# A change to a kernel

A Trainium2 kernel in raw Bass. Each change is traced through the code before it is run; then its result is given, and at the end why.

## The inputs

From the reference program:

~~~python
kernel_name = 'mk_decoder_preln_d2_seqx_r8_9af73f'
~~~

The reference program's inputs, by name, type and shape:

~~~text
x: float32 [64, 64, 128]
ctx_768: float32 [64, 64, 96]
L0_attn_W_in: float32 [512, 128]
L0_attn_conv_w: float32 [256, 1, 4]
L0_attn_conv_b: float32 [256]
L0_attn_W_x: float32 [40, 256]
L0_attn_W_dt: float32 [256, 8]
L0_attn_b_dt: float32 [256]
L0_attn_A_log: float32 [256, 16]
L0_attn_D: float32 [256]
L0_attn_W_out: float32 [128, 256]
L0_xattn_Wq: float32 [128, 128]
L0_xattn_bq: float32 [128]
L0_xattn_Wk: float32 [96, 128]
L0_xattn_bk: float32 [128]
L0_xattn_Wv: float32 [96, 128]
L0_xattn_bv: float32 [128]
L0_xattn_Wo: float32 [128, 128]
L0_xattn_bo: float32 [128]
L0_ffn_Wg: float32 [128, 8]
L0_ffn_W1: float32 [8, 128, 512]
L0_ffn_b1: float32 [8, 512]
L0_ffn_W2: float32 [8, 512, 128]
L0_ffn_b2: float32 [8, 128]
L1_attn_in_proj_weight: float32 [384, 128]
L1_attn_in_proj_bias: float32 [384]
L1_attn_out_proj_weight: float32 [128, 128]
L1_attn_out_proj_bias: float32 [128]
L1_xattn_Wq: float32 [128, 128]
L1_xattn_bq: float32 [128]
L1_xattn_Wk: float32 [96, 128]
L1_xattn_bk: float32 [128]
L1_xattn_Wv: float32 [96, 128]
L1_xattn_bv: float32 [128]
L1_xattn_Wo: float32 [128, 128]
L1_xattn_bo: float32 [128]
L1_ffn_router_w: float32 [8, 128]
L1_ffn_gate_w: float32 [8, 128, 256]
L1_ffn_gate_b: float32 [8, 256]
L1_ffn_up_w: float32 [8, 128, 256]
L1_ffn_up_b: float32 [8, 256]
L1_ffn_down_w: float32 [8, 256, 128]
L1_ffn_down_b: float32 [8, 128]
~~~

## The kernel

This version passes the check below. Parts that the changes do not touch are left out, as marked.

~~~python
import numpy as np
from contextlib import ExitStack
import concourse.bass as bass
from concourse import mybir
BATCH, SEQ, D, DC = 64, 64, 128, 96
TOKENS = BATCH * SEQ
P = 128
GROUP = 512
TILES = GROUP // P
GROUPS = TOKENS // GROUP
EXPERTS = 8
HEADS, HD = 16, 8
LN_EPS = 1e-5
F32 = mybir.dt.float32
BF16 = mybir.dt.bfloat16
I32 = mybir.dt.int32
ALU = mybir.AluOpType
ACT = mybir.ActivationFunctionType
AX = mybir.AxisListType
class Count:
    def __init__(self, sem, base=0):
        self.sem, self.base, self.n = sem, base, 0
    def at(self, n):
        return self.base + n
    def __call__(self, ins):
        ins.then_inc(self.sem, 1)
        self.n += 1
        return ins
def linker(eng, count):
    def link(ins):
        count(ins)
        eng.wait_ge(count.sem, count.at(count.n))
        return ins
    return link
def bc(ap, axis, n):
    ap = ap.unsqueeze(axis)
    shape = list(ap.shape)
    shape[axis] = n
    return ap.broadcast_to(shape)
def rows(dram, g):
    return dram.rearrange("(n p) d -> p n d", p=P)[:, bass.ds(g * TILES, TILES), :]
class Memory:
    def __init__(self, nc, ctx, prefix):
        self.nc, self.ctx, self.prefix = nc, ctx, prefix
        self.sems = []
    def sb(self, name, shape, dt=F32):
        return self.ctx.enter_context(self.nc.sbuf_tensor(f"{self.prefix}_{name}", shape, dt))
    def ps(self, name, shape):
        return self.ctx.enter_context(self.nc.psum_tensor(f"{self.prefix}_{name}", shape, F32))
    def sem(self, name):
        self.sems.append(self.nc.alloc_semaphore(name=f"{self.prefix}_{name}"))
        return self.sems[-1]
    def clear(self):
        self.nc.clear_and_free_semaphores(self.sems)
        self.nc.all_engine_barrier()
class LayerNorm:
    LINKS = 3
# ... lines 58 to 77 left out
def layer_norm_apply(v, x, ln, xn):
    for t in range(TILES):
        ins = v.tensor_scalar(xn[:, t, :], x[:, t, :], ln.mean[:, t:t + 1], ln.rstd[:, t:t + 1],
                              ALU.subtract, ALU.mult)
    return ins
def reach(eng, sem, value):
    if not (isinstance(value, int) and value <= 0):
        eng.wait_ge(sem, value)
def everything(t):
    return t[tuple(slice(None) for _ in t.shape)]
def sequence_rows(dram, half, g, n):
    return dram.rearrange("(s t u) d -> u s t d", u=2, t=BATCH // 2)[half, :, bass.ds(g * TILES, n * TILES), :]
def attention_phase(nc, pre, w, src, dst, ctxT, self_attn=False, guarded=False):
    CLAMP = 10000.0
    C = D if self_attn else DC
    UNITS = 8
    SLOTS = 2 * UNITS
    STEPS = GROUPS // 2
    KEYS = SEQ
    LAG = 2
    SCALE = float(HD) ** -0.5
    HALF = P // 2
    with ExitStack() as ctx:
        m = Memory(nc, ctx, pre)
        ctx.callback(m.clear)
        wq = m.sb("wq", [D, P])
# ... lines 104 to 147 left out
        o_used, rden_done = m.sem("o_used"), m.sem("rden_done")
        ot_psum, ot_ready, y_psum, y_done = m.sem("ot_psum"), m.sem("ot_ready"), m.sem("y_psum"), m.sem("y_done")
        x_out, chain, guard, nan_added = m.sem("x_out"), m.sem("chain"), m.sem("guard"), m.sem("nan_added")
        flag_psum = m.sem("flag_psum")
        block = ctx.enter_context(nc.Block())
        NW = 12
# ... lines 154 to 163 left out
        def two_groups(eng, step):
            step(0, True, False)
            with eng.Fori(1, STEPS - 1) as i:
                step(i, False, False)
            step(STEPS - 1, False, True)
        def at_most(count):
            return min(count, GROUPS) if isinstance(count, int) else count
        def xg(g):
            return x[:, bass.ds(g * TILES, TILES), :]
        loads = [(ident, "ident"), (wq, pre + "_wq"), (wk, pre + "_wk"), (wv, pre + "_wv"), (wo, pre + "_wo"),
                 (bq, pre + "_bq"), (bk, pre + "_bk"), (mask, "mask"), (quarter, "quarter")]
        if guarded:
            loads += [(wv_all, pre + "_wv_all"), (bv_col, pre + "_bv_col")]
        @block.sync
        def _(sp):
            def load(g, n, sem):
                if self_attn:
                    for half in range(2):
                        sp.dma_start(x[half * HALF:(half + 1) * HALF, g * TILES:(g + n) * TILES, :],
                                     sequence_rows(src, half, g, n)).then_inc(sem, 16)
                else:
                    sp.dma_start(x[:, g * TILES:(g + n) * TILES, :],
                                 src.rearrange("(n p) d -> p n d", p=P)[:, g * TILES:(g + n) * TILES, :]
                                 ).then_inc(sem, 16)
            load(0, 1, x_first)
            if not self_attn:
                sp.dma_start(kv[:, :], ctxT).then_inc(kv_in, 16)
            for buf, name in loads[0::2]:
                sp.dma_start(everything(buf), w[name]).then_inc(w_in, 16)
            load(1, GROUPS - 1, x_rest)
            def store(g):
                sp.wait_ge(y_done, g + 1)
                if self_attn:
                    for half in range(2):
                        sp.dma_start(sequence_rows(dst, half, g, 1),
                                     x[half * HALF:(half + 1) * HALF, bass.ds(g * TILES, TILES), :]
                                     ).then_inc(x_out, 16)
                else:
                    sp.dma_start(rows(dst, g), xg(g)).then_inc(x_out, 16)
            sp.wait_ge(x_first, 16 * (2 if self_attn else 1))
            sp.wait_ge(x_rest, 16 * (2 if self_attn else 1))
            with sp.Fori(0, GROUPS) as g:
                store(g)
            sp.wait_ge(x_out, 16 * GROUPS * (2 if self_attn else 1))
        @block.gpsimd
        def _(pool):
            pool.memset(ln.minus_half[:, :], -0.5).then_inc(consts, 1)
            pool.memset(everything(v1), 1.0).then_inc(consts, 1)
            if guarded:
                pool.memset(ones[:, :], 1.0).then_inc(consts, 1)
                pool.memset(nan_sum[:, :], 0.0).then_inc(consts, 1)
            pool.wait_ge(consts, 4 if guarded else 2)
            def rstd(g):
                pool.wait_ge(var_ready, g + 1)
                pool.tensor_tensor(ln.rstd[:, :], ln.var_eps[:, :], ln.minus_half[:, :],
                                   ALU.pow).then_inc(rstd_ready, 1)
            def add_bias(g):
                pool.wait_ge(xn_ready, g + 1)
                pool.tensor_tensor(xg(g), xg(g), bc(bo[:, :], 1, TILES), ALU.add).then_inc(xb_ready, 1)
            def nan_sums(g, par):
                pool.wait_ge(q_ready, g + 1)
                pool.tensor_tensor(nan_sum[:, :], nan_sum[:, :], qT[:, par, 0, :], ALU.add).then_inc(nan_added, 1)
                pool.wait_ge(nan_added, 2 * g + 1)
                pool.wait_ge(k_ready, g + 1)
                pool.tensor_tensor(nan_sum[:, :], nan_sum[:, :], kT[:, par, 0, :], ALU.add).then_inc(nan_added, 1)
                pool.wait_ge(nan_added, 2 * g + 2)
            rstd(0)
            pool.wait_ge(w_in, 16 * NW)
            rstd(1)
            add_bias(0)
            if guarded:
                nan_sums(0, 0)
            def step(i, first, last):
                for s in range(SLOTS):
                    c, u = 2 * i + s // UNITS, s % UNITS
                    if guarded and u == 5 and not (last and s >= UNITS):
                        nan_sums(c + 1, 1 - s // UNITS)
                    if u == 5 and not last:
                        rstd(c + 2)
                    if u == 6 and not (last and s >= UNITS):
                        add_bias(c + 1)
            two_groups(pool, step)
        @block.vector
        def _(v):
# ... lines 248 to 254 left out
            def normal(g):
                reach(v, xT_psum, g)
                v.wait_ge(rstd_ready, g + 1)
                layer_norm_apply(v, xg(g), ln, xn).then_inc(xn_ready, 1)
                v.wait_ge(xn_ready, g + 1)
# ... lines 260 to 314 left out
            def residual(g):
                v.wait_ge(xb_ready, g + 1)
                v.wait_ge(y_psum, g + 1)
                v.tensor_tensor(xg(g), pM[:, 1, :].rearrange("p (t d) -> p t d", d=D), xg(g),
                                ALU.add).then_inc(y_done, 1)
            layer_norm(1, link)
            normal(1)
# ... lines 322 to 326 left out
            LINKS = ln.LINKS
# ... lines 328 to 351 left out
            else:
# ... lines 353 to 365 left out
                for g in range(GROUPS):
                    v.wait_ge(y_psum, g + 1)
                    v.wait_ge(xb_ready, g + 1)
                    v.tensor_tensor(xg(g), pM[:, g % 2, :].rearrange("p (t d) -> p t d", d=D), xg(g),
                                    ALU.add).then_inc(y_done, 1)
        @block.scalar
        def _(act):
            for buf, name in loads[1::2]:
                act.dma_start(everything(buf), w[name]).then_inc(w_in, 16)
            for half in range(2):
                act.dma_start(bv[half * HALF:(half + 1) * HALF, :],
                              w[pre + "_bv"][half].partition_broadcast(HALF)).then_inc(w_in, 16)
            act.dma_start(bo[:, :], w[pre + "_bo"].partition_broadcast(P)).then_inc(w_in, 16)
            act.wait_ge(w_in, 16 * NW)
            act.wait_ge(setup, 1)
# ... lines 381 to 386 left out
            def copy_kv(g):
                if not self_attn:
                    act.wait_ge(kv_in, 16)
                    reach(act, v_psum, g)
                    act.activation(kvg[:, :], kv[:, bass.ds(g * GROUP, GROUP)], ACT.Identity).then_inc(kvg_ready, 1)
            def copy_k(g, par):
                act.wait_ge(k_psum, g + 1)
# ... lines 394 to 409 left out
            def exponent(n, s):
                act.wait_ge(s_used, n + 1)
                act.activation(s_sb[:, s % 4, :], s_sb[:, s % 4, :], ACT.Exp).then_inc(exp_done, 1)
            def copy_pt(n, s):
                act.wait_ge(pt_psum, n + 1)
                reach(act, pv_psum, n - 1)
                act.activation(pt_sb[:, s % 2, :], pPT[:, :], ACT.Identity).then_inc(pt_ready, 1)
            def copy_po(n, s):
                act.wait_ge(pv_psum, n + 1)
                reach(act, o_psum, n - 1)
                act.activation(ot_sb[:, s % 2, :], pOT[:, :], ACT.Identity).then_inc(po_ready, 1)
            def copy_oT(g):
                act.wait_ge(ot_psum, g + 1)
                if guarded:
                    out = oT[:, bass.ds(g * GROUP, GROUP)]
                else:
                    reach(act, y_psum, g)
# ... lines 427 to 457 left out
            N = GROUPS * UNITS
# ... lines 459 to 465 left out
        def _(pe):
# ... lines 467 to 474 left out
            def project_k(g):
# ... lines 476 to 481 left out
                else:
                    reach(pe, y_done, g - 2)
                    reach(pe, v_ready, g)
                pe.matmul(pM[:, 1, :], wk[:, :], (xnT if self_attn else kvg)[:, :],
                          start=True, stop=True).then_inc(k_psum, 1)
            def project_q(g):
                pe.wait_ge(xnT_ready, g + 1)
                pe.matmul(pM[:, 0, :], wq[:, :], xnT[:, :], start=True, stop=True).then_inc(q_psum, 1)
# ... lines 490 to 542 left out
            def project_o(g):
                pe.wait_ge(ot_ready, g + 1)
                pe.wait_ge(v_ready, at_most(g + 3))
                if isinstance(g, int) and g == GROUPS - 1:
                    pe.wait_ge(y_done, g)
                for t in range(TILES):
                    ins = pe.matmul(pM[:, 1, t * P:(t + 1) * P], oT[:, t * P:(t + 1) * P], wo[:, :],
# ... lines 550 to 590 left out
            N = GROUPS * UNITS
# ... lines 592 to 603 left out
            else:
# ... lines 605 to 609 left out
                for g in range(GROUPS):
                    reach(pe, y_done, g - 1)
                    for t in range(TILES):
                        t0 = g * GROUP + t * P
# ... lines 614 to 616 left out
def mamba_phase(nc, pre, w, src, dst):
    N = 16
    RANK = 8
    TAPS = 4
    EXP_AND_LN = "natural_log_exp_and_others"
    PAD = TAPS - 1
    SEQS = GROUP // SEQ
    SLOTS = 2 * N
    STEPS = GROUPS // 2
    XD = 2 * N + RANK
    AHEAD = 3
    with ExitStack() as ctx:
        m = Memory(nc, ctx, pre)
        ctx.callback(m.clear)
        ident = m.sb("ident", [P, P])
# ... lines 632 to 684 left out
        NW = 11
        def two_groups(eng, step):
            step(0, True, False)
            with eng.Fori(1, STEPS - 1) as i:
                step(i, False, False)
            step(STEPS - 1, False, True)
        def at_most(count):
            return min(count, GROUPS) if isinstance(count, int) else count
        def xg(g):
            return x[:, bass.ds(g * TILES, TILES), :]
        @block.sync
        def _(sp):
            def load(g, n, sem):
                sp.dma_start(x[:, g * TILES:(g + n) * TILES, :],
                             src.rearrange("(n p) d -> p n d", p=P)[:, g * TILES:(g + n) * TILES, :]
                             ).then_inc(sem, 16)
            load(0, 1, x_first)
            for buf, name in ((ident, "ident"), (w_in_t, "w_in_t"), (conv_b, "conv_b"), (w_x, "w_x"),
                              (w_dt, "w_dt"), (b_dt, "b_dt"), (a_neg, "a_log"), (d_skip, "d_skip"),
                              (w_out_t, "w_out_t"), (sel, "sel")):
                sp.dma_start(everything(buf), w[name if name == "ident" else f"{pre}_{name}"]).then_inc(w_in, 16)
            sp.dma_start(conv_w[:, :, :, :], w[pre + "_conv_w"].partition_broadcast(P)).then_inc(w_in, 16)
            load(1, GROUPS - 1, x_rest)
            sp.wait_ge(x_first, 16)
            sp.wait_ge(x_rest, 16)
            with sp.Fori(0, GROUPS) as g:
                sp.wait_ge(o_done, g + 1)
                sp.dma_start(rows(dst, g), xg(g)).then_inc(x_out, 16)
            sp.wait_ge(x_out, 16 * GROUPS)
        @block.gpsimd
        def _(pool):
            pool.memset(ln.minus_half[:, :], -0.5).then_inc(consts, 1)
            pool.memset(dA[:, :, :, :, 0:1], 0.0).then_inc(consts, 1)
            pool.memset(xnT[:, :, 0:PAD], 0.0).then_inc(consts, 1)
            pool.wait_ge(consts, 3)
            def rstd(g):
                pool.wait_ge(var_ready, g + 1)
                pool.tensor_tensor(ln.rstd[:, :], ln.var_eps[:, :], ln.minus_half[:, :],
                                   ALU.pow).then_inc(rstd_ready, 1)
            def soft_fix(g):
                pool.wait_ge(ln_ready, g + 1)
                pool.wait_ge(err_ready, g + 1)
                pool.tensor_tensor(lnv[:, :, :], lnv[:, :, :], e1[:, :, :], ALU.subtract).then_inc(fix_ready, 1)
            def times_b(k, s):
                pool.wait_ge(b_ready, k + 1)
                reach(pool, scan_done, k - 3)
                pool.tensor_tensor(dbx[:, s % 4, :, :], u[:, s // N, :, :], bc(b_sb[:, s % 4, :], 1, 2),
                                   ALU.mult).then_inc(dbx_ready, 1)
            rstd(0)
            rstd(1)
            soft_fix(0)
            def step(i, first, last):
                for s in range(SLOTS):
                    c, n = 2 * i + s // N, s % N
                    if n == 0:
                        pool.wait_ge(u_ready, c + 1)
                    times_b(i * SLOTS + s, s)
                    if n == 14 and not last:
                        rstd(c + 2)
                    if n == 14 and not (last and s >= N):
                        soft_fix(c + 1)
            two_groups(pool, step)
# ... lines 747 to 750 left out
            def layer_norm(g, link):
                if isinstance(g, int) and g == 1:
                    v.wait_ge(x_rest, 16)
                layer_norm_stats(v, link, xg(g), ln)
                v.tensor_tensor(ln.var_eps[:, :], ln.m2[:, :], ln.dm2[:, :], ALU.add).then_inc(var_ready, 1)
            def normalised(g):
                reach(v, xT_psum, g)
                v.wait_ge(rstd_ready, g + 1)
                layer_norm_apply(v, xg(g), ln, xn).then_inc(xn_ready, 1)
                v.wait_ge(xn_ready, g + 1)
            def split_rest(g, par):
                v.wait_ge(hi_ready, g + 1)
                v.tensor_tensor(rest[32:64, :], pM[0:32, 0, :], split[0:32, par, :],
                                ALU.subtract).then_inc(rest_ready, 1)
            def split_last(g, par):
                v.wait_ge(mid_ready, g + 1)
                v.tensor_tensor(split[64:96, par, :], rest[32:64, :], split[32:64, par, :],
                                ALU.subtract).then_inc(split_ready, 1)
            def rounding_of_1p(g):
                v.wait_ge(soft_link, 2 * g + 2)
                v.scalar_tensor_tensor(e1[:, :, :], e1p[:, :, :], -1.0, e1[:, :, :], ALU.add,
                                       ALU.subtract).then_inc(err_ready, 1)
            def make_dt(g, par):
                reach(v, da_ready, (g - 1) * N)
                v.wait_ge(fix_ready, g + 1)
                v.wait_ge(relu_ready, g + 1)
                v.tensor_tensor(dt[:, par, :, :], lnv[:, :, :], relu[:, :, :], ALU.add).then_inc(dt_ready, 1)
            def make_u(g, par):
                v.wait_ge(dt_ready, g + 1)
                v.wait_ge(xs_ready, g + 1)
                reach(v, dbx_ready, (g - 1) * N)
                v.tensor_tensor(u[:, par, :, :], dt[:, par, :, :], xs[:, par, :, :], ALU.mult).then_inc(u_ready, 1)
# ... lines 783 to 803 left out
            def gate(g, par):
                v.wait_ge(y_used, g + 1)
                v.wait_ge(zg_ready, g + 1)
                reach(v, o_psum, g)
                v.tensor_tensor(y_gated[:, :, :], y_skip[:, :, :], z_gate[:, :, :], ALU.mult).then_inc(y_ready, 1)
            def residual(g):
                v.wait_ge(o_psum, g + 1)
                v.tensor_tensor(xg(g), pM[:, 1, :].rearrange("p (t d) -> p t d", d=D), xg(g),
                                ALU.add).then_inc(o_done, 1)
# ... lines 813 to 875 left out
            def copy_z(g, half):
                reach(act, zg_ready, g)
                act.wait_ge(z_psum, 2 * g + half + 1)
                act.activation(z[:, half, :], pM[:, 1 - half, :], ACT.Identity).then_inc(z_ready, 1)
            def silu_z(g):
                act.wait_ge(z_ready, 2 * g + 2)
                reach(act, y_ready, g)
                act.activation(z_gate[:, :, :], z[:, :, :], ACT.Silu).then_inc(zg_ready, 1)
# ... lines 884 to 895 left out
            def split_second(g, par):
                act.wait_ge(rest_ready, g + 1)
                act.activation(split[32:64, par, :], rest[32:64, :], ACT.Identity).then_inc(mid_ready, 1)
# ... lines 899 to 909 left out
            def logarithm(g):
                act.wait_ge(soft_link, 2 * g + 2)
                act.activation(lnv[:, :, :], e1p[:, :, :], ACT.Ln).then_inc(ln_ready, 1)
# ... lines 913 to 919 left out
            def copy_b(k, s):
                act.wait_ge(b_psum, k + 1)
                reach(act, dbx_ready, k - 3)
                act.activation(b_sb[:, s % 4, :], pB[:, s % 2, :], ACT.Identity).then_inc(b_ready, 1)
# ... lines 924 to 959 left out
        def _(pe):
# ... lines 961 to 967 left out
            def project_z(g, half):
                pe.wait_ge(relu_ready, g + 1)
                pe.matmul(pM[:, 1 - half, :].rearrange("p (b t) -> p b t", t=SEQ), w_in_t[:, 2 + half, :],
                          xnT[:, :, PAD:PAD + SEQ], start=True, stop=True).then_inc(z_psum, 1)
# ... lines 972 to 991 left out
            def send_b(k, s):
                reach(pe, b_ready, k - 1)
                pe.matmul(pB[:, s % 2, :], sel_bf[:, s % N, :], split[:, s // N, :], start=True,
                          stop=True).then_inc(b_psum, 1)
            def send_c(k, s):
                reach(pe, hc_ready, k - 1)
                pe.matmul(pC[:, s % 2, :], sel_bf[:, N + s % N, :], split[:, s // N, :], start=True,
                          stop=True).then_inc(c_psum, 1)
# ... lines 1000 to 1034 left out
                    if n == N - AHEAD and not (last and half == 1):
                        pe.wait_ge(split_ready, c + 2)
                    if not (last and s >= SLOTS - AHEAD):
                        send_b(k + AHEAD, (s + AHEAD) % SLOTS)
                    if not (first and s < 1):
                        send_c(k - 1, (s - 1) % SLOTS)
                    if not (first and s < 3):
                        add_state(k - 3, (s - 3) % SLOTS, c if n >= 3 else c - 1)
                    if not (last and half == 1):
                        if n == 0:
                            turn_x(c + 1)
                        if n in (2, 3):
                            project_x(c + 1, 0, (0, 1) if n == 2 else (2, 3))
                        if n in (4, 5):
                            project_x(c + 1, 1, (0, 1) if n == 4 else (2, 3))
                        if n == 7:
                            project_bcdt(c + 1, 1 - half)
                        if n == 10:
                            project_dt(c + 1)
                        if n == 13:
                            project_z(c + 1, 0)
                            project_z(c + 1, 1)
                    if n == 8 and not (first and half == 0):
                        project_out(c - 1)
            two_groups(pe, step)
            K = GROUPS * N
            send_c(K - 1, SLOTS - 1)
            for k in range(K - 3, K):
                add_state(k, k % SLOTS, GROUPS - 1)
            project_out(GROUPS - 1)
BLOCK = 256
SUBS = BLOCK // P
BLOCKS = 2 * TOKENS // BLOCK + EXPERTS - 1
CAP = TOKENS + BLOCK
ROW = D + 4
FAR = float(2 ** 20)
def sparse_ffn_phase(nc, pre, w, src, dst, gated):
    HC = 2 if gated else 4
    MM = 4
    E = EXPERTS
    W1, W2 = MM * P, HC * D
    WCAT = W1 + W2 + MM + D
    TPG = TILES * E
    XBUFS, WBUFS = 8, 5
    LANES = GROUPS * TILES
    slots = nc.dram_tensor(f"{pre}_slots", (E * CAP + BLOCK, ROW), F32).ap()
    answers = nc.dram_tensor(f"{pre}_answers", (2 * TOKENS, D), F32).ap()
    with ExitStack() as ctx:
        m = Memory(nc, ctx, pre)
        ctx.callback(m.clear)
        ident = m.sb("ident", [P, P])
        tri = m.sb("tri", [P, P])
        tri_bf = m.sb("tri_bf", [P, P], BF16)
        ones_bf = m.sb("ones_bf", [P, P], BF16)
        wr = m.sb("wr", [D, E])
        rev = m.sb("rev", [P, E])
        region = m.sb("region", [P, E])
        ids = m.sb("ids", [P, GROUPS, 2, TILES], I32)
        plan = m.sb("plan", [1, 16 + E * E + BLOCKS])
        x = m.sb("x", [P, GROUPS * TILES, D])
        stats = m.sb("stats", [P, LANES, 6])
        ln_sum, mean, diff, m2, dm2, var_eps, rstd, minus_half = (
            m.sb(k, [P, LANES]) for k in ("ln_sum", "mean", "diff", "m2", "dm2", "var_eps", "rstd", "minus_half"))
        line = m.sb("line", [P, GROUPS, 2, TILES, ROW])
        pad = m.sb("pad", [P, SUBS, ROW])
        xnT = m.sb("xnT", [D, 2, GROUP])
        lgs = m.sb("lgs", [P, GROUPS, TILES, E])
        max2 = m.sb("max2", [P, GROUPS, TILES])
        max1, kmax1, kmax2 = (m.sb(f"r1_{i}", [P, TILES]) for i in range(3))
        key1, l2, key2, full = (m.sb(f"r8_{i}", [P, TILES, E]) for i in range(4))
        oh = m.sb("oh", [P, 2, TILES, E])
        both = m.sb("both", [P, 2, TILES, E], BF16)
        tile_sum = m.sb("tile_sum", [P, E])
        carry = m.sb("carry", [P, GROUPS + 1, E])
        carry_bf = m.sb("carry_bf", [P, 2, E], BF16)
        at = m.sb("at", [P, 2, TILES, E])
        at_sum = m.sb("at_sum", [P, 2, TILES])
        pos = m.sb("pos", [P, GROUPS, 2, TILES], I32)
        count = m.sb("count", [1, E])
        tail = m.sb("tail", [1, E], I32)
        over = m.sb("over", [1, E, 16])
        nblk = m.sb("nblk", [1, E])
        upto = m.sb("upto", [1, E, E])
        incl = m.sb("incl", [1, E])
        past = m.sb("past", [1, BLOCKS, E])
        which = m.sb("which", [1, BLOCKS])
        before = m.sb("before", [1, BLOCKS])
        table = m.sb("table", [1, 2, BLOCKS], I32)
        weight = m.sb("weight", [P, GROUPS * TILES, 2])
        e2 = m.sb("e2", [P, GROUPS * TILES])
        ex = m.sb("ex", [P, GROUPS * TILES, E]) if gated else None
        zsum = m.sb("zsum", [P, GROUPS * TILES])
        wbuf = m.sb("wbuf", [P, WBUFS, WCAT])
        xblk = m.sb("xblk", [P, XBUFS, SUBS, ROW])
        xT = m.sb("xT", [D, 2, BLOCK])
        hT = m.sb("hT", [P, 2, HC, BLOCK])
        sg = m.sb("sg", [P, 2, HC, BLOCK]) if gated else None
        yblk = m.sb("yblk", [P, XBUFS, SUBS, D])
        ya = m.sb("ya", [P, GROUPS * TILES, 2, D])
        bank = m.ps("bank", [P, 8, GROUP])
        T0, L0, R0 = 0, 2, 4
        H0, Y0, X0 = 0, 4, 6
        consts_in, x_first, x_rest = m.sem("consts_in"), m.sem("x_first"), m.sem("x_rest")
        consts, bf_ready, ids_done = m.sem("consts"), m.sem("bf_ready"), m.sem("ids_done")
        var_ready, rstd_ready, xn_ready = m.sem("var_ready"), m.sem("rstd_ready"), m.sem("xn_ready")
        xT_psum, xnT_ready, twin_ready = m.sem("xT_psum"), m.sem("xnT_ready"), m.sem("twin_ready")
        lg_psum, both_ready, rank_psum, pos_ready = (m.sem("lg_psum"), m.sem("both_ready"), m.sem("rank_psum"),
                                                     m.sem("pos_ready"))
        chain, scattered, pads_in = m.sem("chain"), m.sem("scattered"), m.sem("pads_in")
        count_psum, tail_ready, table_ready = m.sem("count_psum"), m.sem("tail_ready"), m.sem("table_ready")
        exp_ready = m.sem("exp_ready")
        wblk_in = [m.sem(f"wblk_in{i}") for i in range(WBUFS)]
        xblk_in = [m.sem(f"xblk_in{i}") for i in range(XBUFS)]
        y_out = [m.sem(f"y_out{i}") for i in range(XBUFS)]
        bT_psum, bT_ready, h_psum, act_done = (m.sem("bT_psum"), m.sem("bT_ready"), m.sem("h_psum"),
                                               m.sem("act_done"))
        gated_done, y_psum, y_done = m.sem("gated_done"), m.sem("y_psum"), m.sem("y_done")
        ya_in = [m.sem(f"ya_in{i}") for i in range(GROUPS)]
        sum_done, x_out = m.sem("sum_done"), m.sem("x_out")
        block = ctx.enter_context(nc.Block())
        func = ACT.Silu if gated else ACT.Gelu_apprx_tanh
        NW = 7
        def ring_uses(i, n):
            return (BLOCKS - i + n - 1) // n
        @block.sync
        def _(sp):
            def load(g, n, sem):
                sp.dma_start(x[:, g * TILES:(g + n) * TILES, :],
                             src.rearrange("(n p) d -> p n d", p=P)[:, g * TILES:(g + n) * TILES, :]
                             ).then_inc(sem, 16)
            load(0, 1, x_first)
            for buf, name in ((ident, "ident"), (wr, pre + "_wr"), (rev, "rev"), (tri, "tri"), (region, "region"),
                              (ids, "ids"), (plan, "plan")):
                sp.dma_start(everything(buf), w[name]).then_inc(consts_in, 16)
            load(1, GROUPS - 1, x_rest)
            sp.wait_ge(consts, 3)
            sp.dma_start(slots[E * CAP:E * CAP + BLOCK, :].rearrange("(p s) c -> p s c", s=SUBS),
                         pad[:, :, :]).then_inc(pads_in, 16)
            sp.wait_ge(tail_ready, 1)
            for e in range(E):
                t = sp.value_load(tail[0:1, e:e + 1], min_val=0, max_val=E * CAP - BLOCK)
                sp.dma_start(slots[bass.ds(t, BLOCK), :].rearrange("(p s) c -> p s c", s=SUBS),
                             pad[:, :, :]).then_inc(pads_in, 16)
            sp.wait_ge(table_ready, 1)
            for j in range(BLOCKS):
                e = sp.value_load(table[0:1, 1, j:j + 1], min_val=0, max_val=E - 1)
                r = sp.value_load(table[0:1, 0, j:j + 1], min_val=0, max_val=E * CAP // P)
                if j == 0:
                    sp.wait_ge(pads_in, 16 * (E + 1))
                    sp.wait_ge(scattered, 16 * 2 * GROUPS * TILES)
                if j >= XBUFS:
                    sp.wait_ge(y_out[j % XBUFS], 16 * SUBS * (j // XBUFS))
                sp.dma_start(xblk[:, j % XBUFS, :, :],
                             slots.rearrange("(s p) c -> p s c", p=P)[:, bass.ds(r, SUBS), :]
                             ).then_inc(xblk_in[j % XBUFS], 16)
                if j >= WBUFS:
                    sp.wait_ge(y_done, j - WBUFS + 1)
                sp.dma_start(wbuf[:, j % WBUFS, :],
                             w[pre + "_wcat"].rearrange("e p c -> p e c")[:, bass.ds(e, 1), :].rearrange(
                                 "p e c -> p (e c)")).then_inc(wblk_in[j % WBUFS], 16)
            for i in range(XBUFS):
                sp.wait_ge(y_out[i], 16 * SUBS * ring_uses(i, XBUFS))
            for g in range(GROUPS):
                sp.dma_start(ya[:, g * TILES:(g + 1) * TILES, :, :],
                             answers.rearrange("(n p k) d -> p n k d", p=P, k=2)[:, g * TILES:(g + 1) * TILES, :, :]
                             ).then_inc(ya_in[g], 16)
            for g in range(GROUPS):
                sp.wait_ge(sum_done, g + 1)
                sp.dma_start(dst.rearrange("(n p) d -> p n d", p=P)[:, g * TILES:(g + 1) * TILES, :],
                             x[:, g * TILES:(g + 1) * TILES, :]).then_inc(x_out, 16)
            sp.wait_ge(x_out, 16 * GROUPS)
        @block.gpsimd
        def _(pool):
            pool.memset(minus_half[:, :], -0.5).then_inc(consts, 1)
            pool.memset(pad[:, :, 0:D], 0.0).then_inc(consts, 1)
            pool.memset(pad[:, :, D:ROW].bitcast(I32), 2 * TOKENS).then_inc(consts, 1)
            pool.memset(ones_bf[:, :], 1.0).then_inc(consts, 1)
            pool.memset(line[:, :, :, :, D:ROW], 0.0).then_inc(consts, 1)
            pool.memset(carry[:, 0, :], 0.0).then_inc(consts, 1)
            pool.wait_ge(consts, 6)
            for part, (lo, hi) in enumerate(((0, TILES), (TILES, LANES))):
                pool.wait_ge(var_ready, part + 1)
                pool.tensor_tensor(rstd[:, lo:hi], var_eps[:, lo:hi], minus_half[:, lo:hi],
                                   ALU.pow).then_inc(rstd_ready, 1)
            pool.wait_ge(consts_in, 16 * NW)
            pool.tensor_copy(line[:, :, :, :, D:D + 1].bitcast(I32).rearrange("p g k t o -> p g k (t o)"),
                             ids[:, :, :, :]).then_inc(ids_done, 1)
            pool.wait_ge(ids_done, 1)
            for g in range(GROUPS):
                pool.wait_ge(pos_ready, g + 1)
                pool.wait_ge(xn_ready, g + 1)
                for k in range(2):
                    if k == 1:
                        pool.wait_ge(twin_ready, g + 1)
                    for t in range(TILES):
                        pool.indirect_dma_start(slots, bass.IndirectOffsetOnAxis(pos[:, g, k, t:t + 1], 0),
                                                line[:, g, k, t, :], None, bounds_check=E * CAP - 1,
                                                oob_is_err=False).then_inc(scattered, 16)
            for j in range(BLOCKS):
                pool.wait_ge(y_done, j + 1)
                for s in range(SUBS):
                    pool.indirect_dma_start(
                        answers, bass.IndirectOffsetOnAxis(xblk[:, j % XBUFS, s, D:D + 1].bitcast(I32), 0),
                        yblk[:, j % XBUFS, s, :], None, bounds_check=2 * TOKENS - 1,
                        oob_is_err=False).then_inc(y_out[j % XBUFS], 16)
        @block.vector
        def _(v):
            link = linker(v, Count(chain, 0))
            def layer_norm(lo, hi):
                for n in range(lo, hi):
                    ins = v.bn_stats(stats[:, n, :], x[:, n, :])
                link(ins)
                v.tensor_tensor(ln_sum[:, lo:hi], stats[:, lo:hi, 1], stats[:, lo:hi, 4], ALU.add)
                v.tensor_tensor(diff[:, lo:hi], stats[:, lo:hi, 1], stats[:, lo:hi, 4], ALU.subtract)
                link(v.tensor_tensor(m2[:, lo:hi], stats[:, lo:hi, 2], stats[:, lo:hi, 5], ALU.add))
                v.tensor_scalar(mean[:, lo:hi], ln_sum[:, lo:hi], 0.5, None, ALU.mult)
                v.tensor_scalar(m2[:, lo:hi], m2[:, lo:hi], 1.0 / D, LN_EPS, ALU.mult, ALU.add)
                link(v.scalar_tensor_tensor(dm2[:, lo:hi], diff[:, lo:hi], 0.25, diff[:, lo:hi], ALU.mult, ALU.mult))
                v.tensor_tensor(var_eps[:, lo:hi], m2[:, lo:hi], dm2[:, lo:hi], ALU.add).then_inc(var_ready, 1)
            def normal(g):
                v.wait_ge(rstd_ready, 1 if g == 0 else 2)
                for t in range(TILES):
                    n = g * TILES + t
                    ins = v.tensor_scalar(line[:, g, 0, t, 0:D], x[:, n, :], mean[:, n:n + 1], rstd[:, n:n + 1],
                                          ALU.subtract, ALU.mult)
                ins.then_inc(xn_ready, 1)
            def choose(g):
                v.wait_ge(lg_psum, g + 1)
                lg = bank[:, L0 + g % 2, 0:TPG].rearrange("p (t e) -> p t e", e=E)
                revt = bc(rev[:, :], 1, TILES)
                oh1, oh2 = oh[:, 0, :, :], oh[:, 1, :, :]
                link(v.tensor_reduce(max1[:, :], lg, AX.X, ALU.max))
                link(v.tensor_tensor(lgs[:, g, :, :], lg, bc(max1[:, :], 2, E), ALU.subtract))
                link(v.scalar_tensor_tensor(key1[:, :, :], lgs[:, g, :, :], 0.0, revt, ALU.is_ge, ALU.mult))
                link(v.tensor_reduce(kmax1[:, :], key1[:, :, :], AX.X, ALU.max))
                link(v.tensor_tensor(oh1, key1[:, :, :], bc(kmax1[:, :], 2, E), ALU.is_equal))
                link(v.scalar_tensor_tensor(l2[:, :, :], oh1, -3e38, lgs[:, g, :, :], ALU.mult, ALU.add))
                link(v.tensor_reduce(max2[:, g, :], l2[:, :, :], AX.X, ALU.max))
                link(v.tensor_tensor(key2[:, :, :], l2[:, :, :], bc(max2[:, g, :], 2, E), ALU.is_equal))
                link(v.tensor_tensor(key2[:, :, :], key2[:, :, :], revt, ALU.mult))
                link(v.tensor_reduce(kmax2[:, :], key2[:, :, :], AX.X, ALU.max))
                link(v.tensor_tensor(oh2, key2[:, :, :], bc(kmax2[:, :], 2, E), ALU.is_equal))
                if g >= 2:
                    v.wait_ge(rank_psum, g - 1)
                v.tensor_copy(carry_bf[:, g % 2, :], carry[:, g, :])
                v.tensor_tensor(both[:, g % 2, :, :], oh1, oh2, ALU.add).then_inc(both_ready, 1)
                v.wait_ge(both_ready, g + 1)
                link(v.tensor_reduce(tile_sum[:, :], both[:, g % 2, :, :].rearrange("p t e -> p e t"), AX.X,
                                     ALU.add))
                link(v.tensor_tensor(carry[:, g + 1, :], carry[:, g, :], tile_sum[:, :], ALU.add))
            def place(g):
                v.wait_ge(rank_psum, g + 1)
                rank = bank[:, R0 + g % 2, 0:TPG].rearrange("p (t e) -> p t e", e=E)
                link(v.tensor_tensor(full[:, :, :], rank, bc(region[:, :], 1, TILES), ALU.add))
                link(v.tensor_tensor(at[:, :, :, :], oh[:, :, :, :], bc(full[:, :, :], 1, 2), ALU.mult))
                link(v.tensor_reduce(at_sum[:, :, :], at[:, :, :, :], AX.X, ALU.add))
                v.tensor_scalar(pos[:, g, :, :], at_sum[:, :, :], FAR, None, ALU.add).then_inc(pos_ready, 1)
            v.wait_ge(x_first, 16)
            layer_norm(0, TILES)
            v.wait_ge(consts, 6)
            v.wait_ge(consts_in, 16 * NW)
            v.tensor_copy(tri_bf[:, :], tri[:, :]).then_inc(bf_ready, 1)
            normal(0)
            v.wait_ge(x_rest, 16)
            layer_norm(TILES, LANES)
            for g in range(GROUPS):
                if g + 1 < GROUPS and g > 0:
                    normal(g + 1)
                choose(g)
                if g == 0:
                    normal(1)
                place(g)
            v.wait_ge(count_psum, 1)
            link(v.tensor_copy(count[:, :], bank[0:1, R0, 256:256 + E]))
            v.scalar_tensor_tensor(tail[:, :], region[0:1, :], FAR, count[:, :], ALU.add,
                                   ALU.add).then_inc(tail_ready, 1)
            link(v.tensor_tensor(over[:, :, :], bc(count[:, :], 2, 16), bc(plan[0:1, 0:16], 1, E), ALU.is_gt))
            link(v.tensor_reduce(nblk[:, :], over[:, :, :], AX.X, ALU.add))
            link(v.tensor_tensor(upto[:, :, :], plan[0:1, 16:16 + E * E].rearrange("p (a b) -> p a b", b=E),
                                 bc(nblk[:, :], 1, E), ALU.mult))
            link(v.tensor_reduce(incl[:, :], upto[:, :, :], AX.X, ALU.add))
            turn = plan[0:1, 16 + E * E:16 + E * E + BLOCKS]
            link(v.tensor_tensor(past[:, :, :], bc(turn, 2, E), bc(incl[:, :], 1, BLOCKS), ALU.is_ge))
            link(v.tensor_reduce(which[:, :], past[:, :, :], AX.X, ALU.add))
            link(v.tensor_tensor(past[:, :, :], past[:, :, :], bc(nblk[:, :], 1, BLOCKS), ALU.mult))
            link(v.tensor_reduce(before[:, :], past[:, :, :], AX.X, ALU.add))
            link(v.tensor_tensor(before[:, :], turn, before[:, :], ALU.subtract))
            link(v.tensor_scalar(before[:, :], before[:, :], float(SUBS), None, ALU.mult))
            link(v.scalar_tensor_tensor(before[:, :], which[:, :], float(CAP // P), before[:, :], ALU.mult, ALU.add))
            v.tensor_scalar(table[:, 0, :], before[:, :], float(E * CAP // P), None, ALU.min)
            v.tensor_scalar(table[:, 1, :], which[:, :], float(E - 1), None, ALU.min).then_inc(table_ready, 1)
            v.wait_ge(exp_ready, 1)
            if gated:
                link(v.tensor_reduce(zsum[:, :], ex[:, :, :], AX.X, ALU.add))
                link(v.scalar_tensor_tensor(zsum[:, :], zsum[:, :], 1e-9, e2[:, :], ALU.mult, ALU.add))
                link(v.tensor_scalar(zsum[:, :], zsum[:, :], 1.0, None, ALU.add))
            else:
                link(v.tensor_scalar(zsum[:, :], e2[:, :], 1.0, None, ALU.add))
            link(v.reciprocal(weight[:, :, 0], zsum[:, :]))
            link(v.tensor_tensor(weight[:, :, 1], e2[:, :], weight[:, :, 0], ALU.mult))
            def gate_up(j):
                for c in range(HC):
                    if c == 0:
                        v.wait_ge(act_done, j + 1)
                        v.wait_ge(h_psum, 2 * j + 2)
                        reach(v, y_psum, j - 1)
                    ins = v.scalar_tensor_tensor(
                        hT[:, j % 2, c, :], bank[:, H0 + 2 * (j % 2) + 1, c * BLOCK:(c + 1) * BLOCK],
                        wbuf[:, j % WBUFS, W1 + W2 + HC + c:W1 + W2 + HC + c + 1], sg[:, j % 2, c, :],
                        ALU.add, ALU.mult)
                ins.then_inc(gated_done, 1)
            def answer(j):
                v.wait_ge(y_psum, j + 1)
                reach(v, y_out[j % XBUFS], 16 * SUBS * (j // XBUFS))
                v.tensor_tensor(yblk[:, j % XBUFS, :, :],
                                bank[:, Y0 + j % 2, 0:BLOCK].rearrange("p (s d) -> p s d", d=D),
                                bc(wbuf[:, j % WBUFS, W1 + W2 + MM:WCAT], 1, SUBS), ALU.add).then_inc(y_done, 1)
            for j in range(BLOCKS):
                if gated:
                    gate_up(j)
                    if j >= 1:
                        answer(j - 1)
                else:
                    answer(j)
            if gated:
                answer(BLOCKS - 1)
            for g in range(GROUPS):
                v.wait_ge(ya_in[g], 16)
                for k in range(2):
                    for t in range(g * TILES, (g + 1) * TILES):
                        ins = v.scalar_tensor_tensor(x[:, t, :], ya[:, t, k, :], weight[:, t, k:k + 1], x[:, t, :],
                                                     ALU.mult, ALU.add)
                    if k == 0:
                        link(ins)
                ins.then_inc(sum_done, 1)
        @block.scalar
        def _(act):
            for g in range(GROUPS):
                act.wait_ge(xT_psum, g + 1)
                reach(act, lg_psum, g - 1)
                act.activation(xnT[:, g % 2, :], bank[:, T0 + g % 2, :], ACT.Identity).then_inc(xnT_ready, 1)
                act.activation(line[:, g, 1, :, 0:D], line[:, g, 0, :, 0:D], ACT.Identity).then_inc(twin_ready, 1)
            act.wait_ge(pos_ready, GROUPS)
            ins = act.activation(e2[:, :], max2[:, :, :].rearrange("p g t -> p (g t)"), ACT.Exp)
            if gated:
                ins = act.activation(ex[:, :, :].rearrange("p n e -> p (n e)"),
                                     lgs[:, :, :, :].rearrange("p g t e -> p (g t e)"), ACT.Exp)
            ins.then_inc(exp_ready, 1)
            def copy_bT(j):
                act.wait_ge(bT_psum, j + 1)
                reach(act, h_psum, 2 * (j - 1))
                act.activation(xT[:, j % 2, :], bank[:, X0 + j % 2, 0:BLOCK], ACT.Identity).then_inc(bT_ready, 1)
            copy_bT(0)
            copy_bT(1)
            for j in range(BLOCKS):
                if gated:
                    act.wait_ge(h_psum, 2 * j + 1)
                    reach(act, gated_done, j - 1)
                else:
                    reach(act, y_psum, j - 1)
                for c in range(HC):
                    if not gated and c % 2 == 0:
                        act.wait_ge(h_psum, 2 * j + c // 2 + 1)
                    ins = act.activation((sg if gated else hT)[:, j % 2, c, :],
                                         bank[:, H0 + 2 * (j % 2) + c // 2, c % 2 * BLOCK:(c % 2 + 1) * BLOCK], func,
                                         bias=wbuf[:, j % WBUFS, W1 + W2 + c:W1 + W2 + c + 1])
                    if c % 2 == 1:
                        ins.then_inc(act_done, 1)
                if j + 2 < BLOCKS:
                    copy_bT(j + 2)
        @block.tensor
        def _(pe):
            pe.wait_ge(consts_in, 16 * NW)
            def turn_x(g):
                pe.wait_ge(xn_ready, g + 1)
                reach(pe, xnT_ready, g - 1)
                for t in range(TILES):
                    ins = pe.transpose(bank[:, T0 + g % 2, t * P:(t + 1) * P], line[:, g, 0, t, 0:D], ident[:, :])
                ins.then_inc(xT_psum, 1)
            def logits(g):
                pe.wait_ge(xnT_ready, g + 1)
                reach(pe, both_ready, g - 1)
                for t in range(TILES):
                    ins = pe.matmul(bank[:, L0 + g % 2, t * E:(t + 1) * E], xnT[:, g % 2, t * P:(t + 1) * P], wr[:, :],
                                    start=True, stop=True)
                ins.then_inc(lg_psum, 1)
            def ranks(g):
                pe.wait_ge(both_ready, g + 1)
                reach(pe, pos_ready, g - 1)
                out = bank[:, R0 + g % 2, 0:TPG].rearrange("p (t e) -> p t e", e=E)
                pe.matmul(out, tri_bf[:, :], both[:, g % 2, :, :], start=True, stop=False)
                pe.matmul(out, ones_bf[:, :], bc(carry_bf[:, g % 2, :], 1, TILES), start=False, stop=False)
                for t in range(TILES - 1):
                    ins = pe.matmul(out[:, t + 1:TILES, :], ones_bf[:, :],
                                    bc(both[:, g % 2, t, :], 1, TILES - 1 - t), start=False, stop=(t == TILES - 2))
                ins.then_inc(rank_psum, 1)
            turn_x(0)
            pe.wait_ge(bf_ready, 1)
            for g in range(GROUPS):
                logits(g)
                if g + 1 < GROUPS:
                    turn_x(g + 1)
                ranks(g)
            last = (GROUPS - 1) % 2
            out = bank[:, R0, 256:256 + E]
            pe.wait_ge(pos_ready, GROUPS - 1)
            pe.matmul(out, ones_bf[:, :], carry_bf[:, last, :], start=True, stop=False)
            for t in range(TILES):
                ins = pe.matmul(out, ones_bf[:, :], both[:, last, t, :], start=False, stop=(t == TILES - 1))
            ins.then_inc(count_psum, 1)
            def turn_block(j):
                pe.wait_ge(xblk_in[j % XBUFS], 16 * (j // XBUFS + 1))
                reach(pe, bT_ready, j - 1)
                for s in range(SUBS):
                    ins = pe.transpose(bank[:, X0 + j % 2, s * P:(s + 1) * P], xblk[:, j % XBUFS, s, 0:D], ident[:, :])
                ins.then_inc(bT_psum, 1)
            def hidden(j):
                pe.wait_ge(bT_ready, j + 1)
                pe.wait_ge(wblk_in[j % WBUFS], 16 * (j // WBUFS + 1))
                for b in range(2):
                    if gated and b == 1:
                        reach(pe, gated_done, j - 1)
                    else:
                        reach(pe, act_done, (j - 1) if gated else 2 * (j - 2) + b + 1)
                    for c in (2 * b, 2 * b + 1):
                        ins = pe.matmul(bank[:, H0 + 2 * (j % 2) + b, c % 2 * BLOCK:(c % 2 + 1) * BLOCK],
                                        wbuf[:, j % WBUFS, c * P:(c + 1) * P], xT[:, j % 2, :], start=True, stop=True)
                    ins.then_inc(h_psum, 1)
            def output(j):
                if gated:
                    pe.wait_ge(gated_done, j + 1)
                else:
                    pe.wait_ge(act_done, 2 * j + 2)
                reach(pe, y_done, j - 1)
                for s in range(SUBS):
                    for c in range(HC):
                        ins = pe.matmul(bank[:, Y0 + j % 2, s * P:(s + 1) * P], hT[:, j % 2, c, s * P:(s + 1) * P],
                                        wbuf[:, j % WBUFS, W1 + c * D:W1 + (c + 1) * D],
                                        start=(c == 0), stop=(c == HC - 1))
                ins.then_inc(y_psum, 1)
            turn_block(0)
            turn_block(1)
            hidden(0)
            for j in range(BLOCKS):
                if j + 2 < BLOCKS:
                    turn_block(j + 2)
                if j + 1 < BLOCKS:
                    hidden(j + 1)
                output(j)
def decoder_program(nc, w, y):
    between = [nc.dram_tensor(f"x_{i}", (TOKENS, D), F32).ap() for i in range(5)]
    mamba_phase(nc, "M", w, w["x"], between[0])
    attention_phase(nc, "X0", w, between[0], between[1], w["ctxT"], guarded=True)
    sparse_ffn_phase(nc, "F0", w, between[1], between[2], gated=False)
    attention_phase(nc, "S1", w, between[2], between[3], None, self_attn=True)
    attention_phase(nc, "X1", w, between[3], between[4], w["ctxT"])
    sparse_ffn_phase(nc, "F1", w, between[4], y, gated=True)
def layouts(i):
    f = {
        "x": i["x"].reshape(TOKENS, D),
        "ctxT": i["ctx_768"].reshape(TOKENS, DC).T,
        "ident": np.eye(P, dtype=np.float32),
        "mask": (np.arange(P)[:, None] // HD % 4 == np.arange(4)[None]).astype(np.float32),
        "quarter": (np.arange(P)[:, None] // 32 == np.arange(4)[None]).astype(np.float32),
        "rev": np.broadcast_to(np.arange(EXPERTS, 0, -1, dtype=np.float32), (P, EXPERTS)),
        "M_sel": (np.arange(96)[:, None] % 32 == np.arange(32)[None]).astype(np.float32),
    }
    n = "L0_attn_"
    f["M_w_in_t"] = i[n + "W_in"].T.reshape(D, 4, P)
    f["M_conv_w"] = i[n + "conv_w"].reshape(2, P, 4).transpose(2, 0, 1)
    f["M_conv_b"] = i[n + "conv_b"].reshape(2, P).T
    f["M_w_x"] = np.roll(i[n + "W_x"].T, -8, axis=1).reshape(2, P, 40).transpose(1, 0, 2)
    f["M_w_dt"] = i[n + "W_dt"].T.reshape(8, 2, P)
    f["M_b_dt"] = i[n + "b_dt"].reshape(2, P).T
    f["M_a_log"] = i[n + "A_log"].reshape(2, P, 16).transpose(1, 0, 2)
    f["M_d_skip"] = i[n + "D"].reshape(2, P).T
    f["M_w_out_t"] = i[n + "W_out"].T.reshape(2, P, D).transpose(1, 0, 2)
    def by_parity(a):
        return a.reshape(len(a), HEADS // 2, 2, HD).transpose(0, 2, 1, 3).reshape(len(a), 2, D // 2)
    for pre, n in (("X0", "L0_xattn_"), ("X1", "L1_xattn_")):
        f[pre + "_wq"], f[pre + "_wk"], f[pre + "_wo"] = i[n + "Wq"], i[n + "Wk"], i[n + "Wo"]
        f[pre + "_wv"], f[pre + "_bv"] = by_parity(i[n + "Wv"]), by_parity(i[n + "bv"][None])[0]
        f[pre + "_bq"], f[pre + "_bk"], f[pre + "_bo"] = i[n + "bq"][:, None], i[n + "bk"][:, None], i[n + "bo"]
    f["X0_wv_all"], f["X0_bv_col"] = i["L0_xattn_Wv"], i["L0_xattn_bv"][:, None]
    wt = i["L1_attn_in_proj_weight"].reshape(HEADS, 3, HD, D)
    bt = i["L1_attn_in_proj_bias"].reshape(HEADS, 3, HD)
    f["S1_wq"], f["S1_wk"] = (wt[:, k].reshape(P, D).T for k in range(2))
    f["S1_wv"] = by_parity(wt[:, 2].reshape(P, D).T)
    f["S1_wo"] = i["L1_attn_out_proj_weight"].T
    f["S1_bq"], f["S1_bk"] = (bt[:, k].reshape(P)[:, None] for k in range(2))
    f["S1_bv"], f["S1_bo"] = by_parity(bt[:, 2].reshape(1, P))[0], i["L1_attn_out_proj_bias"]
    token = (np.arange(GROUPS * TILES)[None] * P + np.arange(P)[:, None]).reshape(P, GROUPS, 1, TILES)
    f["ids"] = (2 * token + np.arange(2)[:, None]).astype(np.int32)
    f["tri"] = np.triu(np.ones((P, P), np.float32), 1)
    f["region"] = np.broadcast_to(np.arange(EXPERTS, dtype=np.float32) * CAP - FAR, (P, EXPERTS))
    f["plan"] = np.concatenate([np.arange(16) * BLOCK, np.tri(EXPERTS).ravel(), np.arange(BLOCKS)])[None].astype(np.float32)
    def concatenated(up, b_up, down, b_down):
        e = EXPERTS
        down = down.reshape(e, -1, P, D).transpose(0, 2, 1, 3).reshape(e, P, -1)
        return np.concatenate([up, down, b_up.reshape(e, 4, P).transpose(0, 2, 1),
                               np.broadcast_to(b_down[:, None], (e, P, D))], 2)
    n = "L0_ffn_"
    f["F0_wr"] = i[n + "Wg"]
    f["F0_wcat"] = concatenated(i[n + "W1"], i[n + "b1"], i[n + "W2"], i[n + "b2"])
    n = "L1_ffn_"
    f["F1_wr"] = i[n + "router_w"].T
    f["F1_wcat"] = concatenated(np.concatenate([i[n + "gate_w"], i[n + "up_w"]], 2),
                                np.concatenate([i[n + "gate_b"], i[n + "up_b"]], 1), i[n + "down_w"], i[n + "down_b"])
    return {k: np.ascontiguousarray(a) for k, a in f.items()}
def kernel(**inputs):
    import concourse.bacc as _bacc
    from concourse.bass_utils import run_bass_kernel_spmd as _run
    nc = _bacc.Bacc("TRN2", target_bir_lowering=False, num_devices=1)
    arrays, w = {}, {}
    for name, a in layouts({k: np.asarray(a) for k, a in inputs.items()}).items():
        arrays[f"in_{name}"] = a
        w[name] = nc.dram_tensor(f"in_{name}", a.shape, mybir.dt.from_np(a.dtype), kind="ExternalInput").ap()
    y = nc.dram_tensor("out", (TOKENS, D), F32, kind="ExternalOutput").ap()
# ... lines 1553 to 1556 left out
~~~

## The check

Each version is built for the chip and then run in the instruction-level simulator with its race detector on. The run must end, and the outputs must be finite and agree with the reference within bounds. A version can fail by a data race, a semaphore race, a deadlock, NaN or inf, wrong values, a read of memory that it has not written, or a refusal by the build. The simulator fills memory that was never written with NaN and refuses most reads of bytes that still belong to an earlier tile.

## Change 1, to the kernel above

~~~diff
--- before.py
+++ after.py
@@ -1177,7 +1177,6 @@
                              pad[:, :, :]).then_inc(pads_in, 16)
             sp.wait_ge(table_ready, 1)
             for j in range(BLOCKS):
-                e = sp.value_load(table[0:1, 1, j:j + 1], min_val=0, max_val=E - 1)
                 r = sp.value_load(table[0:1, 0, j:j + 1], min_val=0, max_val=E * CAP // P)
                 if j == 0:
                     sp.wait_ge(pads_in, 16 * (E + 1))
@@ -1187,11 +1186,6 @@
                 sp.dma_start(xblk[:, j % XBUFS, :, :],
                              slots.rearrange("(s p) c -> p s c", p=P)[:, bass.ds(r, SUBS), :]
                              ).then_inc(xblk_in[j % XBUFS], 16)
-                if j >= WBUFS:
-                    sp.wait_ge(y_done, j - WBUFS + 1)
-                sp.dma_start(wbuf[:, j % WBUFS, :],
-                             w[pre + "_wcat"].rearrange("e p c -> p e c")[:, bass.ds(e, 1), :].rearrange(
-                                 "p e c -> p (e c)")).then_inc(wblk_in[j % WBUFS], 16)
             for i in range(XBUFS):
                 sp.wait_ge(y_out[i], 16 * SUBS * ring_uses(i, XBUFS))
             for g in range(GROUPS):
@@ -1384,9 +1378,21 @@
                 act.wait_ge(bT_psum, j + 1)
                 reach(act, h_psum, 2 * (j - 1))
                 act.activation(xT[:, j % 2, :], bank[:, X0 + j % 2, 0:BLOCK], ACT.Identity).then_inc(bT_ready, 1)
+            def load_weights(j):
+                if j >= WBUFS:
+                    act.wait_ge(y_done, j - WBUFS + 1)
+                e = act.value_load(table[0:1, 1, j:j + 1], min_val=0, max_val=E - 1)
+                act.dma_start(wbuf[:, j % WBUFS, :],
+                              w[pre + "_wcat"].rearrange("e p c -> p e c")[:, bass.ds(e, 1), :].rearrange(
+                                  "p e c -> p (e c)")).then_inc(wblk_in[j % WBUFS], 16)
+            act.wait_ge(table_ready, 1)
+            for j in range(WBUFS - 1):
+                load_weights(j)
             copy_bT(0)
             copy_bT(1)
             for j in range(BLOCKS):
+                if j + WBUFS - 1 < BLOCKS:
+                    load_weights(j + WBUFS - 1)
                 if gated:
                     act.wait_ge(h_psum, 2 * j + 1)
                     reach(act, gated_done, j - 1)
~~~

### Trace

1. Hunks, in order.
 - Hunk 1 (SP, `sparse_ffn_phase`): removes `e = sp.value_load(table[0:1, 1, j:j + 1], ...)`; the read of `table[0:1, 0, ...]` into `r` stays.
 - Hunk 2 (SP): removes the wait `sp.wait_ge(y_done, j - WBUFS + 1)` and the DMA into `wbuf[:, j % WBUFS, :]` that increments `wblk_in[j % WBUFS]`.
 - Hunk 3 (ACT): adds `load_weights(j)`, holding the same wait, value load and DMA on ACT's queue; adds `act.wait_ge(table_ready, 1)`, a prologue for j = 0..WBUFS-2, and in the loop a call `load_weights(j + WBUFS - 1)` ahead of the activations of block j.
 No shape, bank or tile size changes. Constants: WBUFS = 5, XBUFS = 8, BLOCKS = 2*4096/256 + 7 = 39.

2. Hunk 1, the new reader of `table`. DVE writes `table[:, 0, :]`, then `table[:, 1, :]` with `.then_inc(table_ready, 1)`. ACT reads row 1 after `act.wait_ge(table_ready, 1)`, and the increment sits on the instruction that writes row 1, so those bytes are complete. `table` is I32 on partition 0, in SBUF, and the bounds 0..7 match `ALU.min` with E-1. Closed by `act.wait_ge(table_ready, 1)`.

3. Does that new wait block anything that `table_ready` needs? ACT reaches it after the routing copies and after `ins.then_inc(exp_ready, 1)`. DVE produces `table_ready` after `count_psum`, which needs PE and routing copies ACT has already issued. DVE's own `v.wait_ge(exp_ready, 1)` comes after `table_ready`. The order has no cycle.

4. Hunk 2, waits that left with the block. SP no longer waits on `y_done`. Its next `xblk` load is still gated by `sp.wait_ge(y_out[j % XBUFS], 16 * SUBS * (j // XBUFS))` for j >= 8. At j = 8 that is `y_out[0]` >= 32: both scatters of block 0 are complete, and they follow `pool.wait_ge(y_done, 1)`. Block 0's y came after PE's transposes read `xblk` slot 0. The lost wait is not needed for `xblk`.

5. Hunk 3, legality. A DMA issued from ACT is hardware-generated, and the Trainium skill's DMA page names SP and ACT as the issuers of that kind. The transfer is plain fp32 DRAM to SBUF, with no cast. The code already issues DMAs from ACT in `attention_phase`. Nothing here is refused on the printed rules.

6. Slot reuse in `wbuf`. `load_weights(5)` writes slot 0 after `y_done` >= 1. `y_done` 1 is `answer(0)`, the last reader of block 0's slot (its down bias). PE's reads end at `y_psum` 1, which `answer(0)` waits for. ACT's bias reads of block 0 precede `act_done`, which leads to PE's output in the ungated form, and to `gated_done` and then PE's output in the gated one. Every earlier reader is therefore ordered. PE's `wblk_in[0]` waits are 16, 32, ...; the second increment starts only after `y_done` 1, past PE's wait for 16. No data race or semaphore race here.

7. The moved wait now stands in ACT's stream ahead of ACT's own work. Can ACT wait for something that needs a later ACT instruction? In loop trip j, `load_weights(j + 4)` waits, when j + 4 >= 5, for `y_done` >= j. So from trip 1 ACT needs `answer(j-1)` before the activations of block j. This must be tested in both forms.

8. Ungated form (F0, HC = 4).
 - j = 0: `load_weights(4)` has no wait.
 - j = 1: ACT waits for `y_done` >= 1. DVE's order is `answer(0)`, `answer(1)`, ..., with no ACT wait between. `answer(0)` needs `y_psum` 1. PE's trip 0 is `turn_block(2)`, `hidden(1)`, `output(0)`.
 - `turn_block(2)` needs `bT_ready` 1, from `copy_bT(0)` in the prologue. `hidden(1)` needs `bT_ready` 2, from `copy_bT(1)`, and weights 1 from the prologue; its `act_done` targets are 2*(1-2)+b+1 = -1 and 0, which are skipped. `output(0)` needs `act_done` 2, from ACT's trip 0.
 - All of these precede ACT's trip 1, so `y_done` reaches 1.
 - Middle trip j = 10: ACT needs `y_done` 10, hence `output(9)`. Before it PE runs `turn_block(11)` (`bT_ready` 10) and `hidden(10)` (`bT_ready` 11, from `copy_bT(10)` at the end of ACT trip 8; `act_done` 17 and 18, by ACT trip 8). `output(9)` needs `act_done` 20, from ACT trip 9. All are earlier.
 - Last call: j = 34 loads block 38 after `y_done` 34; trips 35 to 38 make no call.
 F0 loses overlap but ends.

9. Gated form (F1, HC = 2). `act_done` rises once per block, since only c = 1 has c % 2 == 1. DVE's loop is:
 `gate_up(j)` / `if j >= 1: answer(j - 1)`.
 So DVE's order is `gate_up(0)`, `gate_up(1)`, `answer(0)`, `gate_up(2)`, `answer(1)`, and so on. `gate_up(j)` starts with `v.wait_ge(act_done, j + 1)`.
 - ACT trip 0: `load_weights(4)` needs no wait; activations of block 0 set `act_done` to 1; then `copy_bT(2)`.
 - DVE: `gate_up(0)` sees `act_done` 1 and sets `gated_done` to 1. Next is `gate_up(1)`, which waits for `act_done` >= 2.
 - ACT trip 1: 1 + 4 = 5 < 39, so `load_weights(5)` executes `act.wait_ge(y_done, 1)`.
 - `y_done` 1 comes only from `answer(0)`, placed on DVE after `gate_up(1)`.
 - `act_done` 2 comes only from ACT's block 1 activations, placed after `load_weights(5)`.
 ACT waits for DVE and DVE waits for ACT.

10. Could either wait be met another way? `y_done` is incremented only in `answer`; `act_done` only in ACT's activation loop. Both are fresh semaphores of the phase. The Trainium skill's PSUM page gives the ScalarE and VectorE queues as strict FIFO, and the waits are issued in program order, so `answer(0)` cannot pass `gate_up(1)`, nor can activations of block 1 pass the `y_done` wait. PE can finish `output(0)` once `gated_done` is 1, raising `y_psum` to 1, but that does not let DVE reach `answer(0)`. The cycle does not depend on DMA or engine timing.

11. Contrast with the earlier placement: SP held the `y_done` wait, and ACT's block 1 activations needed only `h_psum` 3 and `gated_done` 0. Weights 1 were already loaded into a different slot, so ACT could raise `act_done` to 2 while SP waited. Moving the wait into ACT's stream created the dependency.

12. Remaining places: the omitted phases (parts of `project_o`, `scan` and others) are untouched. Allocation sizes do not grow. The F0 accesses showed no race in steps 2 to 6, so nothing printed fails before F1.

13. Weighing: one fault, certain on every schedule. F1 stops with ACT in trip 1 at `y_done` >= 1 and DVE at `act_done` >= 2. F0's ungated path completes. The forecast is a deadlock.

Verdict before the run: it deadlocks (chance of passing: 3 in 100).

### Result

The version deadlocked.

~~~text
DeadlockException: Deadlock detected!
simulate(): machine quiescent with 21 timeline(s) still parked — deadlock:
  Core 0: DVE waits for ACT, ACT waits for DVE.
  The program has branches, so an instruction said to be still to come may never run.
  Core 0: DVE is stuck at I-17906 (EventSemaphore, just before kernel.py:1335): F1_act_done (Sem147) is 1 and must be >= 2. ACT I-18416 (Activation, kernel.py:1404) would add 1, but comes 6 instructions after I-18401, where ACT is stuck; 37 more instructions would add to it.
  Core 0: ACT is stuck at I-18401 (TensorLoad, kernel.py:1384): F1_y_done (Sem150) is 0 and must be >= 1. DVE I-17910 (TensorTensor, kernel.py:1343) would add 1, but comes 3 instructions after I-17906, where DVE is stuck; 38 more instructions would add to it.
  Core 0: PL is stuck at I-17182 (RegisterMove, just before kernel.py:1230): F1_y_done (Sem150) is 0 and must be >= 1. DVE I-17910 (TensorTensor, kernel.py:1343) would add 1, but comes 3 instructions after I-17906, where DVE is stuck; 38 more instructions would add to it.
  Core 0: SP is stuck at I-20382 (FusedRegOps, just before kernel.py:1186): F1_y_out0 (Sem136) is 0 and must be >= 32. PL I-17183 (DMACopy, 
~~~

## Trying a fix

Step 9 found it: ACT I-18401, in load_weights(5), needs F1_y_done 1 from DVE's I-17910, while DVE's I-17906 needs F1_act_done 2 from ACT's I-18416. PL waits for the same F1_y_done; SP's F1_y_out0 needs PL, whose line is cut.

~~~diff
--- before.py
+++ after.py
@@ -1392,6 +1392,4 @@
             copy_bT(1)
             for j in range(BLOCKS):
-                if j + WBUFS - 1 < BLOCKS:
-                    load_weights(j + WBUFS - 1)
                 if gated:
                     act.wait_ge(h_psum, 2 * j + 1)
@@ -1409,4 +1407,6 @@
                 if j + 2 < BLOCKS:
                     copy_bT(j + 2)
+                if j + WBUFS - 1 < BLOCKS:
+                    load_weights(j + WBUFS - 1)
         @block.tensor
         def _(pe):
~~~

At the end of trip j, ACT has issued act_done j + 1 in F1, so gate_up(j) and then answer(j - 1) can supply y_done j. PE's output(j - 1) needs only earlier work: copies, weights, `gated_done` j from gate_up(j - 1), and earlier answers. Block j + 4 is loaded three PE trips before hidden(j + 4) stands in the way. Slot reuse keeps the y_done wait. The remaining risk is a later F1 fault that the deadlock hid; it looks small. Chance of passing: 94 in 100.

The patched version passed the check.

The pass confirms that the moved call ends the deadlock and that no second fault hid behind it; the patched version was not run on a chip. The patch cures the fault and keeps the `wbuf` loads on ACT's queue. ACT still stops at `y_done` >= j before block j + 1's activations, a wait that SP held before the change. In the deadlock message PL's line is whole; the line that is cut is SP's. No other printed place needs the same mending.

## Why change 1 failed

The deciding rule comes from the code: a wait must not precede, on its own queue, the work its supplier needs. In the kernel before the change SP held the wait, and none of the work that `answer` needs stood behind it.

A chip would be harmed too: the two waits need each other, and the Trainium skill's page on debugging hangs lists unsatisfiable semaphore waits as a cause of hangs. A chip was not run.

The trace in hindsight. Step 9 decided it, with step 10 closing the other ways out.

The recounts hold: 39 blocks, `y_done` >= j in trip j, targets -1 and 0 for `hidden(1)`, 17 and 18 for `hidden(10)`. The message agrees with 39: one increment plus 38 more for `y_done`, and `act_done` at 1 plus one plus 37.

The results settle four doubts. The build accepts the load and DMA on ACT. F0 ends, as step 8 held. SP stands at `F1_y_out0` >= 32, the value of step 4. The patched version passed, so the slot reuse of step 6 also holds with the later call, and no left-out line hid a further fault.

To carry over. When a wait moves onto another engine's queue, list what its supplier needs and check that none of it is issued later on that same engine, in each form the code takes (here gated and ungated).
